# A change to a kernel

A Trainium2 kernel in raw Bass. Each change is traced through the code before it is run; then its result is given, and at the end why.

## The inputs

From the reference program:

~~~python
kernel_name = 'mk_gnn_preln_d4_gnn_r8_73d48a'
~~~

The reference program's inputs, by name, type and shape:

~~~text
x: float32 [6250, 64]
src: int32 [200000]
dst: int32 [200000]
edge_attr_64: float32 [200000, 64]
edge_weight: float32 [200000]
L0_gnn_W1: float32 [64, 64]
L0_gnn_b1: float32 [64]
L0_gnn_W2: float32 [64, 64]
L0_gnn_b2: float32 [64]
L0_gnn_G1: float32 [64, 64]
L0_gnn_g1: float32 [64]
L0_gnn_G2: float32 [64, 64]
L0_gnn_g2: float32 [64]
L1_gnn_W: float32 [64, 64]
L1_gnn_b: float32 [64]
L2_gnn_W: float32 [64, 64]
L2_gnn_b: float32 [64]
L3_gnn_Wl0: float32 [64, 64]
L3_gnn_bl0: float32 [64]
L3_gnn_Wr0: float32 [64, 64]
L3_gnn_Wl1: float32 [64, 64]
L3_gnn_bl1: float32 [64]
L3_gnn_Wr1: float32 [64, 64]
~~~

## The kernel

This version passes the check below. Parts that the changes do not touch are left out, as marked.

~~~python
import concourse.bass as bass
from concourse import mybir
from contextlib import ExitStack
P = 128
N_NODES, N_EDGES, D = 6250, 200000, 64
NW = -(-N_NODES // P)
NWP = NW + NW % 2
NODES = NW * P
DUMMY = NODES - 1
CH = 512
R = 8
EDGES = -(-N_EDGES // (R * P)) * R * P
TILES = EDGES // P
# ... lines 14 to 16 left out
TSTEPS = TILES + NW - 1
R0 = 4
TURNS = TSTEPS // R
BLOCKS = NW * NW
BSTEPS = TILES + BLOCKS - 1
G = 4
UNITS = BSTEPS // G
# ... lines 24 to 30 stand in the diff
MW = D + 1
EPS = 1e-5
def ds(start, size):
    return bass.DynSlice(start, size)
def wait(eng, sem, value):
    if not isinstance(value, int) or value > 0:
        eng.wait_ge(sem, value)
def gnn_kernel(nc, x, edge_t, dst_tiles, src_tiles, src_rows, dst_rows, w_rows, w1g1, w2g2, b1g1, b2g2,
               w_gcn, w_l2, w_l0, w_r0, w_l1, w_r1, b_gcn, b_l2, b_l0, b_l1, out):
    f32, bf16, i32 = mybir.dt.float32, mybir.dt.bfloat16, mybir.dt.int32
    ALU, ACT, AX = mybir.AluOpType, mybir.ActivationFunctionType, mybir.AxisListType
    ctx = ExitStack()
    with ctx:
        def sb(name, shape, dt=f32):
            return ctx.enter_context(nc.sbuf_tensor(name, shape, dt))
        def sem(name):
# ... lines 47 to 53 stand in the diff
        ACC = sb("ACC", [P, NWP, MW])
        s12 = sb("s12", [P, 2 * WIDE])
        s1v, s2v = s12[:, 0:WIDE], s12[:, WIDE:2 * WIDE]
        S1 = s1v[:, 0:NWP * D].rearrange("p (a b) -> p a b", b=D)
        S2 = s2v[:, 0:NWP * D].rearrange("p (a b) -> p a b", b=D)
        count = sb("count", [P, NWP])
        scale1 = sb("scale1", [P, NWP])
        scale2 = sb("scale2", [P, NWP])
        scale3 = sb("scale3", [P, NWP])
# ... lines 63 to 70 left out
        laid = sb("laid", [P, 3 * TSTEPS])
        skey = laid[:, 0:TSTEPS]
        sget = laid[:, TSTEPS:2 * TSTEPS].bitcast(i32)
        swgt = laid[:, 2 * TSTEPS:3 * TSTEPS]
        hilo = sb("hilo", [P, 2 * TILES])
# ... lines 76 to 82 left out
        run = skey[:, 0:TILES]
# ... lines 84 to 87 left out
        ident = sb("ident", [P, P])
        before = sb("before", [P, P])
# ... lines 90 to 96 left out
        mark = sb("mark", [32, P])
        block_at = sb("block_at", [32, P])
        parts = sb("parts", [P, ROWS // 4 * 4 + TCH])
        wst_i = sb("wst_i", [NW, 4], i32)
        wst = sb("wst", [NW, 4])
# ... lines 102 to 107 stand in the diff
        w2s = sb("w2s", [P, P])
        b1s = sb("b1s", [P, 1])
        b2s = H[:, 0:CH // D, :].rearrange("p a b -> p (a b)")
        b2t = H[:, CH // D:2 * CH // D, :].rearrange("p a b -> p (a b)")
        b2u = H[:, 2 * CH // D:3 * CH // D, :].rearrange("p a b -> p (a b)")
# ... lines 113 to 117 left out
        ring = sb("ring", [P, (UNITS - UNITS0) * G])
# ... lines 119 to 129 left out
        got = sb("got", [P, 2, R, D])
        oh = sb("oh", [P, 2, R, P])
# ... lines 132 to 137 left out
        flat = recf.rearrange("p t k -> p (t k)")
        same = flat[:, 0:BSTEPS + 1]
        sums = flat[:, BSTEPS + 1:BSTEPS + 1 + 2 * G * P].rearrange("p (r j n) -> p r j n", r=2, j=G)
        bone = flat[:, BSTEPS + 1 + 2 * G * P:BSTEPS + 1 + 4 * G * P].bitcast(bf16).rearrange(
            "p (r n j) -> p r n j", r=2, j=2 * G)
        bkey = [slot_i[:, :].bitcast(bf16).rearrange("p (u j) -> p u j", j=2 * G),
                ring[:, :].bitcast(bf16).rearrange("p (u j) -> p u j", j=2 * G)]
# ... lines 145 to 153 stand in the diff
        s_v = sem("s_v")
        s_cnt, s_tot, s_wst, s_wind, s_wsum, s_win = (sem(n) for n in ("s_cnt", "s_tot", "s_wst", "s_wind", "s_wsum", "s_win"))
        s_slot, s_stg, s_sc = sem("s_slot"), sem("s_stg"), [sem(f"s_sc{i}") for i in range(2)]
        s_xc = [sem(f"s_xc{i}") for i in range(R0)]
        s_mm1, s_h1, s_mm2, s_sl, s_msg, s_oh0, s_scat, s_acc = (sem(n) for n in (
            "s_mm1", "s_h1", "s_mm2", "s_sl", "s_msg", "s_oh0", "s_scat", "s_acc"))
        s_dp, s_do, s_dm = sem("s_dp"), sem("s_do"), sem("s_dm")
# ... lines 161 to 180 stand in the diff
        LINEARS = [1, 1, 2, 2]
        def load(eng, ap, top):
            _, values = nc.values_load_multi_w_load_instructions(
                ap, engines=[eng.engine], min_val=0, max_val=top,
                skip_runtime_bounds_check_because="counts of windows that have begun, the first of which always has, and steps at which they begin")
            return values
        def windows(eng, tab, s, n):
# ... lines 188 to 193 stand in the diff
            sp.dma_start(drow_i, dst_rows).then_inc(s_rows, 16)
            sp.dma_start(wrow, w_rows).then_inc(s_rows, 16)
            sp.dma_start(X[:, :, :], x).then_inc(s_x, 16)
            sp.dma_start(dtile_i, dst_tiles).then_inc(s_dt, 16)
            sp.dma_start(stile_i, src_tiles).then_inc(s_st, 16)
            sp.dma_start(w1s[:, :, :], w1g1.rearrange("p (h n) -> p h n", h=2)).then_inc(s_w, 16)
            sp.dma_start(b2s, b2g2).then_inc(s_w, 16)
            for to, of in [(w2s, w2g2), (b1s, b1g1)] + list(
                    zip(wns, (w_gcn, w_l2, w_l0, w_r0, w_l1, w_r1))) + list(zip(bns, (b_gcn, b_l2, b_l0, b_l1))):
                sp.dma_start(to[:, :], of).then_inc(s_w, 16)
            sp.wait_ge(s_win, 1)
            def chunk(s, u, w):
                c = less(s, w, CHUNKS - 1)
                wait(sp, s_mm1, s - R0 + 1)
                sp.dma_start(xs[:, u, :], edge_t[ds(c, 1), :, :].rearrange("a p e -> (a p) e")).then_inc(s_xc[u], 16)
# ... lines 209 to 213 left out
            for p in range(2):
                sp.wait_ge(s_sc[p], 16 * R * (TILES // R // 2))
            sp.wait_ge(s_kept, 1)
            sp.dma_start(rec[:, :, :], records.rearrange("(p t) k -> p t k", p=P)).then_inc(s_rec, 16)
            for k in range(2):
                sp.wait_ge(s_tab, k + 1)
                sp.dma_start(table.rearrange("(w p) f -> p w f", p=P), S1[:, 0:NW, :]).then_inc(s_tst, 16)
                rows = sget if k == 1 else dget
# ... lines 222 to 250 stand in the diff
            sp.dma_start(out[full * P:N_NODES, :], X[0:N_NODES - full * P, full, :]).then_inc(s_out, 16)
            sp.wait_ge(s_out, 32)
        @block.gpsimd
        def _(pool):
# ... lines 255 to 261 left out
            nc.gpsimd.memset(ident[:, :], 0.0).then_inc(s_pc, 1)
# ... lines 263 to 269 left out
            def scatter(i, p):
# ... lines 271 to 273 left out
                nc.gpsimd.tensor_copy(idx_s[:, p, :], slot_i[:, ds(t * R, R)]).then_inc(s_stg, 1)
                nc.gpsimd.tensor_copy(rec_s[:, p, :, :], rec[:, ds(t * R, R), :]).then_inc(s_stg, 1)
                pool.wait_ge(s_stg, t * 2 + 2)
                pool.sem_inc(s_begun, 1)
# ... lines 278 to 285 left out
            def gather(k, i, p):
                pool.wait_ge(s_idx[p], (i + (k * (TURNS // 2) + 1)) * 16)
                pool.sem_inc(s_begun, 1)
                for u in range(R):
                    pool.indirect_dma_start(got[:, p, u, :], None, table,
                                            bass.IndirectOffsetOnAxis(ap=idx_s[:, p, u:u + 1], axis=0)).then_inc(s_g[p], 16)
# ... lines 292 to 299 left out
        def _(act):
# ... lines 301 to 305 left out
            def silu1(s, u):
                act.wait_ge(s_mm1, s + 1)
                wait(act, s_mm2, s - 1)
                nc.scalar.activation(h1[:, u, :].rearrange("p (a b) -> p a b", a=2), ps[:, 2 * u:2 * u + 2, 0:CH // 2],
                                     ACT.Silu, bias=b1s[:, 0:1]).then_inc(s_h1, 1)
            def gate(s, u):
                act.wait_ge(s_mm2, s + 1)
                wait(act, s_msg, s - 1)
                v = ps[:, 4 + u, :].rearrange("p (q d) -> p q d", q=QT)
                nc.scalar.activation(sl[:, u, :, :], v[:, :, 0:D], ACT.Silu)
                nc.scalar.activation(th[:, u, :, :], v[:, :, D:2 * D], ACT.Tanh, scale=0.5).then_inc(s_sl, 1)
# ... lines 317 to 326 left out
            def linear(k):
                for g, pairs in enumerate(GROUPS):
                    for o in range(LINEARS[k]):
                        at_n[0] += 1
# ... lines 331 to 349 stand in the diff
                    if k < 2:
                        act.wait_ge(s_var, 3 + 2 * k)
                        sc = scale1 if k == 0 else scale2
                        nc.scalar.activation(sc[:, :], sc[:, :], ACT.Sqrt).then_inc(s_std, 1)
                if k == 0:
                    linear(0)
                    for g in range(0, BSTEPS, SPAN):
                        act.wait_ge(s_pl, g // SPAN + 1)
                        m = min(SPAN, BSTEPS - g)
# ... lines 359 to 377 stand in the diff
        @block.tensor
        def _(pe):
            pe.wait_ge(s_const, 6)
            pe.wait_ge(s_cnt, 1)
            nc.tensor.matmul(ps[:, 0, 0:NW], before[:, :], cnt[:, 0, :], start=True, stop=False)
            nc.tensor.matmul(ps[:, 0, 0:NW], ones[:, :], cex[:, 0, :], start=False, stop=True).then_inc(s_tot, 1)
            def blocks(i, p, first, last):
                pe.wait_ge(s_hp, i * 2 + (p + 1))
                for u in range(R):
                    ins = nc.tensor.matmul(ps[0:NW, 3, 0:NW], hone[:, p, 0, u, :], hone[:, p, 1, u, :], start=first and u == 0,
                                           stop=last and u == R - 1, skip_group_check=True)
                ins.then_inc(s_hm, 1)
# ... lines 390 to 398 left out
            for w in range(NW):
                ins = nc.tensor.matmul(ps[0:32, 0, 0:P], bhi[:, w, :], blo[:, w, :], start=w == 0, stop=w == NW - 1)
            ins.then_inc(s_bhm, 1)
            pe.wait_ge(s_pre, 1)
            nc.tensor.matmul(ps[0:32, 0, P:P + 1], before[0:32, 0:32], part[0:32, 0:1], start=True, stop=True).then_inc(s_prem, 1)
            for n, steps in enumerate((CSTEPS, TSTEPS, TSTEPS)):
                pe.wait_ge(s_wind, n + 1)
                nc.tensor.matmul(ps[0:1, 3, 0:NW], wst[:, 1:2], ident[0:NW, 0:NW], start=True, stop=True)
                for j in range(0, steps, 512):
                    m = min(512, steps - j)
                    last = nc.tensor.matmul(ps[0:1, 4 + j // 512, 0:m], ones[0:NW, 0:1], s2v[0:NW, TILES + j:TILES + j + m],
                                            start=True, stop=True)
                last.then_inc(s_wsum, 1)
# ... lines 412 to 414 left out
            def up(s, u):
                wait(pe, s_h1, s - 1)
                pe.wait_ge(s_xc[u], 16 * (s // R0 + 1) if isinstance(s, int) else (s - u) * (16 // R0) + 16)
                for h in range(2):
                    last = nc.tensor.matmul(ps[:, 2 * (u % 2) + h, 0:CH // 2], w1s[:, h, :],
                                            xs[:, u, :], start=True, stop=True)
                last.then_inc(s_mm1, 1)
            def mid(s, u):
# ... lines 423 to 425 left out
                for q in range(QT):
                    last = nc.tensor.matmul(ps[:, 4 + u, q * P:(q + 1) * P], h1[:, u, q * P:(q + 1) * P], w2s[:, :],
                                            start=False, stop=q == QT - 1)
                last.then_inc(s_mm2, 1)
            def scat(s, u):
# ... lines 431 to 433 left out
                for q in range(QT):
                    last = nc.tensor.matmul(ps[:, 6 + u, 0:MW], oh0[:, u, q, :], msg[:, u, q, :],
# ... lines 436 to 452 left out
            def degree(i, p, first, last):
                pe.wait_ge(s_do, i * 2 + (p + 1))
                for u in range(R):
                    ins = nc.tensor.matmul(ps[:, 7, 0:NW], ohd[:, u, :], ohw[:, u, :], start=first and u == 0,
                                           stop=last and u == R - 1, skip_group_check=True)
                ins.then_inc(s_dm, 1)
            at_n, ev_n = [0], [0]
            def linear(k):
                ws = {0: [0], 1: [1], 2: [2, 3], 3: [4, 5]}[k]
# ... lines 462 to 464 left out
                def turn(g):
                    for o in range(n_op):
                        for j, pair in enumerate(GROUPS[g]):
                            last = nc.tensor.transpose(ps[:, 2 * (g % 2) + o, j * P:(j + 1) * P],
                                                       srcs[o][:, 2 * pair:2 * pair + 2, :].rearrange("p a b -> p (a b)"),
                                                       ident[:, :])
                        last.then_inc(s_tp, 1)
                turn(0)
                for g in range(len(GROUPS)):
# ... lines 474 to 479 left out
                    for j in range(len(GROUPS[g])):
                        for o in range(n_op):
                            last = nc.tensor.matmul(ps[:, 4 + g % 2, j * P:(j + 1) * P], at[:, g % 2, o, j * P:(j + 1) * P],
                                                    wns[ws[o]][:, :], start=o == 0, stop=o == n_op - 1)
                    last.then_inc(s_y, 1)
# ... lines 485 to 491 stand in the diff
                ins.then_inc(s_mm, 1)
            def layout():
                pe.wait_ge(s_cast, 1)
                for k in range(3):
                    if k == 2:
                        pe.wait_ge(s_te, 1)
                    for c in range(TCH):
                        m = min(P, TILES - c * P)
                        last = nc.tensor.transpose(ps[0:m, 4 * (k % 2) + c // 4, c % 4 * P:c % 4 * P + P],
                                                   recf[:, c * P:c * P + m, k], ident[:, :])
                    last.then_inc(s_tr, 1)
                pe.wait_ge(s_te, 3)
                pe.wait_ge(s_ex, 1)
                for j in range(0, BSTEPS, 512):
                    m = min(512, BSTEPS - j)
                    last = nc.tensor.matmul(ps[:, j // 512, 0:m], ones[0:32, :], same[0:32, j:j + m], start=True, stop=True)
                last.then_inc(s_exm, 1)
                n_ex, n_sel = 1, 0
                for steps, keys in ((BSTEPS, 2), (TSTEPS, 3)):
                    for g in range(0, steps, SPAN):
# ... lines 512 to 514 left out
                        rows = 32 if keys == 2 else NW
                        nc.tensor.matmul(ps[:, 6, 0:m], ones[0:rows, :], tmp[3][0:rows, 0:m], start=True, stop=True).then_inc(s_exm, 1)
                        for c in range(TCH):
# ... lines 518 to 520 left out
                            for k in range(keys):
                                last = nc.tensor.matmul(ps[:, k, 0:m], tt[0:r, k, c, :], sel[0:r, c % 2, 0:m],
                                                        start=c == 0, stop=c == TCH - 1, skip_group_check=True)
                            last.then_inc(s_selm, 1)
            def unit(n, v):
                pe.wait_ge(s_bo, n + 1)
                wait(pe, s_bs, n * G - G)
                for j in range(G):
                    ins = nc.tensor.matmul(ps[:, 4 + v % 2, j * P:(j + 1) * P], bone[:, v % 2, :, j], bone[:, v % 2, :, G + j],
                                           start=True, stop=True)
                ins.then_inc(s_bm, 1)
# ... lines 532 to 538 left out
            with pe.Fori(1, DEGREE_TURNS // 2, 1) as i:
                for p in range(2):
# ... lines 541 to 543 left out
                    degree(i, p, False, p == 1)
            with pe.Fori(DEGREE_TURNS // 2, TURNS // 2, 1) as i:
# ... lines 546 to 548 left out
                add_up(1, 0, p)
            with pe.Fori(1, TURNS // 2, 1) as i:
                for p in range(2):
                    add_up(1, i, p)
# ... lines 553 to 574 stand in the diff
            chain = [0]
            def link(ins):
                chain[0] += 1
                ins.then_inc(s_v, 1)
                dve.wait_ge(s_v, chain[0])
# ... lines 580 to 582 left out
            link(V.tensor_single_scalar(tmp_i, srow_i, 7, op=ALU.logical_shift_right))
# ... lines 584 to 591 left out
            def tally(key):
                n = count_n[0]
                with dve.Fori(0, NW, 1) as w:
                    V.tensor_scalar(mask, key, wcol[:, ds(w, 1)], None, ALU.is_equal, ALU.add,
                                    accum_out=cnt[:, n, ds(w, 1)]).then_inc(s_v, 1)
# ... lines 597 to 599 left out
                V.tensor_tensor_scan(cex[:, n, 1:NW], ones[:, 0:NW - 1], cnt[:, n, 0:NW - 1], 0.0,
                                     ALU.mult, ALU.add).then_inc(s_cnt, 1)
# ... lines 602 to 606 left out
            with dve.Fori(0, NW, 1) as w:
                n0 = chain[0]
                V.tensor_scalar(mask, hi_f[:, :], wcol[:, ds(w, 1)], None, ALU.is_equal).then_inc(s_v, 1)
                dve.wait_ge(s_v, w * 3 + (n0 + 1))
                V.tensor_tensor_scan(run, ones[:, 0:1].broadcast_to([P, TILES]), mask, base[:, ds(w, 1)],
                                     ALU.mult, ALU.add).then_inc(s_v, 1)
# ... lines 613 to 672 left out
            for n, (bank, shift, last) in enumerate(((2, 9, CHUNKS - 1), (2, 7, TILES - 1), (1, 7, TILES - 1))):
# ... lines 674 to 683 left out
                tab = (dwin_c, dwin_t, swin_t)[n]
                for j in range(0, steps, 512):
                    m = min(512, steps - j)
                    ins = V.tensor_single_scalar(tab[:, j:j + m], ps[0:1, 4 + j // 512, 0:m], -1.0, op=ALU.add)
# ... lines 688 to 787 left out
            def degree(i, p):
                t = i * 2 + p
                wait(dve, s_dm, t)
                wide = lambda v, n: v.rearrange("p (r a) -> p r a", a=1).broadcast_to([P, R, n])
                V.tensor_tensor(ohd, iota_q.broadcast_to([P, R, P]), wide(lo_f[:, ds(t * R, R)], P), ALU.is_equal)
                V.tensor_tensor(ohw[:, :, :], wcol[:, :].rearrange("p (a n) -> p a n", a=1).broadcast_to([P, R, NW]),
                                wide(hi_f[:, ds(t * R, R)], NW), ALU.is_equal).then_inc(s_dp, 1)
                dve.wait_ge(s_dp, t + 1)
                V.tensor_tensor(ohw[:, :, :], ohw[:, :, :], wide(wgt[:, ds(t * R, R)], NW), ALU.mult).then_inc(s_do, 1)
# ... lines 797 to 825 left out
            def layout():
                dve.wait_ge(s_rec, 16)
                for k in range(2):
                    ins = V.tensor_copy(recf[:, :, k:k + 1], rec[:, :, k:k + 1])
# ... lines 830 to 845 left out
                for j in range(0, BSTEPS, 512):
                    m = min(512, BSTEPS - j)
                    ins = V.tensor_scalar(same[:, j:j + m], ps[:, j // 512, 0:m], -1.0, 1.0, ALU.mult, ALU.add)
                link(ins)
                n_ex, n_sel = 1, 0
                t_tile, t_a, t_b, t_rows = tmp[0:4]
                a_i, b_i = t_a.bitcast(i32), t_b.bitcast(i32)
                for steps, keys in ((BSTEPS, 2), (TSTEPS, 3)):
                    for g in range(0, steps, SPAN):
# ... lines 855 to 857 left out
                        if keys == 2:
                            V.tensor_tensor(*spanned(t_rows[0:32, 0:m], block_at, g // P, m // P)).then_inc(s_ex, 1)
# ... lines 860 to 863 left out
                        else:
                            V.tensor_scalar(t_rows[0:NW, 0:m], iota[0:NW, g:g + m], wst[:, 1:2], None, ALU.is_ge).then_inc(s_ex, 1)
# ... lines 866 to 870 left out
                        for c in range(TCH):
                            wait(dve, s_selm, n_sel - 1)
                            n_sel += 1
                            V.tensor_scalar(sel[:, c % 2, 0:m], t_tile[:, 0:m], parts[:, col + c:col + c + 1], None,
                                            ALU.is_equal).then_inc(s_sel, 1)
                        if keys == 2:
# ... lines 877 to 883 left out
                            for k, window in ((0, t_b), (1, t_a)):
                                u = 0
                                while u < m // G:
                                    u0 = g // G + u
                                    tab = int(u0 >= UNITS0)
                                    n = min(m // G - u, (UNITS if tab else UNITS0) - u0)
                                    to = bkey[tab][:, u0 - tab * UNITS0:u0 - tab * UNITS0 + n, G * k:G * k + G]
                                    by = lambda v: v[:, u * G:(u + n) * G].rearrange("p (u j) -> p u j", j=G)
                                    ins = V.scalar_tensor_tensor(out=to, in0=by(window), scalar=-float(P), in1=by(ps[:, k, :]),
                                                                 op0=ALU.mult, op1=ALU.add)
                                    u += n
                            link(ins)
# ... lines 896 to 911 stand in the diff
                            link(V.tensor_scalar(t_a[:, 0:m], t_a[:, 0:m], -float(P), None, ALU.mult))
                            dve.wait_ge(s_selm, n_sel)
                            V.tensor_tensor(skey[:, g:g + m], ps[:, 0, 0:m], t_a[:, 0:m], ALU.add)
                            V.tensor_copy(sget[:, g:g + m], ps[:, 1, 0:m])
                            link(V.tensor_copy(swgt[:, g:g + m], ps[:, 2, 0:m]))
                V.tensor_copy(bone_iota, iota[:, 0:P].rearrange("p (n a) -> p n a", a=1).broadcast_to([P, P, 2 * G]))
                link(V.memset(sums[:, 1, G - 1:G, :], 0.0))
            def unit_ones(n, v, tab):
                wait(dve, s_bm, n - 1)
# ... lines 921 to 1009 stand in the diff
            V.memset(scale3[:, 0:1], 0.0).then_inc(s_op, 1)
            sc1 = lambda ww, nw: scale1[:, ww].rearrange("p (w a) -> p w a", a=1).broadcast_to([P, nw, D])
            products(lambda ww, nw, y: V.tensor_tensor(S1[:, ww, :], y, sc1(ww, nw), ALU.mult))
            V.tensor_copy(ACC[:, :, 0:D], S1[:, :, :]).then_inc(s_tab, 1)
            layout()
            spread(0)
            link(V.tensor_tensor(S1[:, :, :], ACC[:, :, 0:D], bc(scale1), ALU.mult))
            link(V.tensor_tensor(S1[:, :, :], S1[:, :, :], bias(bns[0], NWP), ALU.add))
            link(V.scalar_tensor_tensor(out=X[:, :, :], in0=S1[:, :, :], scalar=0.0, in1=X[:, :, :],
                                        op0=ALU.max, op1=ALU.add))
            layernorm()
            dve.wait_ge(s_dm, DEGREE_TURNS)
# ... lines 1022 to 1025 left out
            V.tensor_copy(ACC[:, :, 0:D], S1[:, :, :]).then_inc(s_tab, 1)
            spread(1)
            V.tensor_tensor(S1[:, :, :], ACC[:, :, 0:D], bc(scale2), ALU.mult).then_inc(s_op, 1)
            dve.wait_ge(s_op, 2)
            link(V.tensor_tensor(X[:, :, :], X[:, :, :], bias(bns[1], NWP), ALU.add))
            products(lambda ww, nw, y: V.tensor_tensor(X[:, ww, :], X[:, ww, :], y, ALU.add))
            layernorm()
            link(V.tensor_scalar(scale3[:, :], count[:, :], 1.0, None, ALU.max))
            link(V.reciprocal(scale3[:, :], scale3[:, :]))
# ... lines 1035 to 1049 stand in the diff
            link(V.tensor_scalar(H[:, :, :], S2[:, :, :], 0.0, None, ALU.max))
            V.memset(mean[:, 0:1], 0.0).then_inc(s_tab, 1)
            means(1)
            link(V.tensor_tensor(X[:, :, :], X[:, :, :], bias(bns[3], NWP), ALU.add))
            products(lambda ww, nw, y: V.tensor_tensor(X[:, ww, :], X[:, ww, :], y, ALU.add))
            V.memset(mean[:, 0:1], 0.0).then_inc(s_fin, 1)
def kernel(**inputs):
# ... lines 1057 to 1068 left out
    def rows(b):
# ... lines 1070 to 1103 left out
    return run(nc, [sent], core_ids=[0]).results[0]["out_0"]
~~~

## The check

Each version is built for the chip and then run in the instruction-level simulator with its race detector on. The run must end, and the outputs must be finite and agree with the reference within bounds. A version can fail by a data race, a semaphore race, a deadlock, NaN or inf, wrong values, a read of memory that it has not written, or a refusal by the build. The simulator fills memory that was never written with NaN and refuses most reads of bytes that still belong to an earlier tile.

## Change 1, to the kernel above

~~~diff
--- before.py
+++ after.py
@@ -24,7 +24,10 @@
 UNITS0 = TILES // R // 2 * 4
 ROWS = BSTEPS // P
 SPAN = 512
+DG = NW // 4
+PIECES = [6] * 7 + [7]
 TCH = -(-TILES // P)
+SPARE = (DG + 1) * NW * P * 4
 OVER = 65536 // NW + 1
 DEGREE_TURNS = TILES // R
 WIDE = 3328
@@ -47,7 +50,7 @@
             return ctx.enter_context(nc.semaphore(name))
         records = nc.dram_tensor("records", (EDGES, 4), i32).ap()
         table = nc.dram_tensor("table", (NODES, D), f32).ap()
-        dense = nc.dram_tensor("dense", ((NW + 2) * P * NW, P), f32).ap()
+        dense = nc.dram_tensor("dense", (SPARE + (2 * G + 1) * P * 4, P), f32).ap()
         places = nc.dram_tensor("places", (1, BSTEPS), i32).ap()
         X = sb("X", [P, NWP, D])
         H = sb("H", [P, NWP, D])
@@ -102,6 +105,7 @@
         wbeg = [sb(f"wbeg{i}", [1, NW], i32) for i in range(2)]
         dwin_c = sb("dwin_c", [1, CSTEPS], i32)
         place_s = dwin_c[:, 0:6 * G]
+        place_p = dwin_c[:, 6 * G:12 * G]
         dwin_t = sb("dwin_t", [1, TSTEPS], i32)
         swin_t = sb("swin_t", [1, TSTEPS], i32)
         w1s = sb("w1s", [P, 2, P])
@@ -145,9 +149,8 @@
         tt = s12[:, 0:3 * TCH * P].rearrange("p (k c e) -> p k c e", k=3, c=TCH)
         sel = s12[:, 3 * TCH * P:3 * TCH * P + 2 * SPAN].rearrange("p (r n) -> p r n", r=2)
         tmp = [H[:, SPAN // D * i:SPAN // D * (i + 1), :].rearrange("p a b -> p (a b)") for i in range(6)]
-        HALF = NW // 2 + 1
-        strips = [(flat[:, 0:HALF * P], flat[:, HALF * P:NW * P]),
-                  (laid[:, 0:HALF * P], hilo[:, 0:(NW - HALF) * P])]
+        pieces = [flat[:, 0:6 * SPAN], flat[:, 6 * SPAN:12 * SPAN], hilo[:, 0:6 * SPAN], laid[:, 0:7 * SPAN]]
+        agg_t = ring[0:D, 2 * SPAN:3 * SPAN]
         ps = ctx.enter_context(nc.psum_tensor("ps", [P, 8, 512], f32))
         s_w, s_x, s_dt, s_st, s_rows = sem("s_w"), sem("s_x"), sem("s_dt"), sem("s_st"), sem("s_rows")
         s_const, s_pc = sem("s_const"), sem("s_pc")
@@ -161,20 +164,20 @@
         s_rec = sem("s_rec")
         s_idx, s_g = ([sem(f"{n}{i}") for i in range(2)] for n in ("s_idx", "s_g"))
         s_oh, s_mm, s_add = sem("s_oh"), sem("s_mm"), [sem(f"s_add{i}") for i in range(R)]
-        s_wt = sem("s_wt")
         s_key, s_lay, s_lay2, s_kept = sem("s_key"), sem("s_lay"), sem("s_lay2"), sem("s_kept")
         s_hp, s_hm, s_bh, s_bhm, s_pre, s_prem = (sem(n) for n in ("s_hp", "s_hm", "s_bh", "s_bhm", "s_pre", "s_prem"))
         s_cast, s_tr, s_te, s_ex, s_exm, s_sel, s_selm = (sem(n) for n in (
             "s_cast", "s_tr", "s_te", "s_ex", "s_exm", "s_sel", "s_selm"))
-        s_pl, s_pld, s_pls = sem("s_pl"), [sem(f"s_pld{i}") for i in range(2)], sem("s_pls")
+        s_pl, s_pld, s_pls, s_ppls, s_gw = sem("s_pl"), [sem(f"s_pld{i}") for i in range(2)], sem("s_pls"), sem("s_ppls"), sem("s_gw")
         s_bo, s_bm, s_bs, s_bw = sem("s_bo"), sem("s_bm"), sem("s_bs"), [sem(f"s_bw{i}") for i in range(2)]
-        s_strip, s_pd, s_pe = [sem(f"s_strip{i}") for i in range(2)], sem("s_pd"), sem("s_pe")
-        s_fetched = sem("s_fetched")
+        s_piece, s_pd, s_gs, s_gt, s_gb = [sem(f"s_piece{i}") for i in range(4)], sem("s_pd"), sem("s_gs"), sem("s_gt"), sem("s_gb")
+        s_fetched, s_turned = sem("s_fetched"), sem("s_turned")
         s_begun, s_placed = sem("s_begun"), sem("s_placed")
         s_var, s_std = sem("s_var"), sem("s_std")
         s_op, s_tp, s_at, s_y, s_ev = sem("s_op"), sem("s_tp"), sem("s_at"), sem("s_y"), sem("s_ev")
         s_tab, s_tst, s_fin, s_out = sem("s_tab"), sem("s_tst"), sem("s_fin"), sem("s_out")
         block = ctx.enter_context(nc.Block())
+        FETCHES = DEGREE_TURNS // 2 + TURNS // 2 + 1
         N_WEIGHTS = 4 + 6 + 4
         PASSES = 4
         GROUPS = [list(range(g, min(g + 4, NWP // 2))) for g in range(0, NWP // 2, 4)]
@@ -188,6 +191,18 @@
             return load(eng, tab[0:1, ds(s, n)], NW - 1)
         def less(a, b, top):
             return nc.s_assert_within(a - b, 0, top, skip_runtime_bounds_check_because="each step goes to a window or to a tile, and window w begins w steps or more after the first")
+        def fetch(eng, to, s, n, count):
+            eng.dma_start(to[0:1, 0:count * G], places[0:1, ds(n * G, count * G)]).then_inc(s, 16)
+        def fetched(eng, s, m):
+            eng.wait_ge(s, m * 16 + 16)
+            eng.sem_inc(s_fetched, 1)
+        def write(eng, table_s, n, v, parity, half):
+            slot = (v + parity) % 2
+            at_rows = load(eng, table_s[0:1, v * G + 2 * half:v * G + 2 * half + 2], SPARE + 2 * G * P * 4 - 1)
+            eng.wait_ge(s_bs, n * G + (2 * half + 2))
+            for j in range(2):
+                eng.dma_start(dense[ds(at_rows[j], P * 4), :].rearrange("(p s) n -> p (s n)", p=P)[:, 0:P],
+                              sums[:, slot, 2 * half + j, :]).then_inc(s_bw[slot], 16)
         @block.sync
         def _(sp):
             sp.dma_start(srow_i, src_rows).then_inc(s_rows, 16)
@@ -222,29 +237,64 @@
                 def stage(i, p):
                     wait(sp, s_mm, k * TURNS + i * 2 + p - 1)
                     sp.dma_start(idx_s[:, p, :], rows[:, ds((i * 2 + p) * R, R)]).then_inc(s_idx[p], 16)
-                for p in range(2):
-                    stage(0, p)
-                with sp.Fori(1, TURNS // 2, 1) as i:
+                def turn(i, units, number, last=False):
+                    if units:
+                        first, count = units
+                        fetch(sp, place_p, s_ppls, first, count)
+                    stage(i, 1)
+                    if units:
+                        fetched(sp, s_ppls, number)
+                        for v in range(count // 2):
+                            write(sp, place_p, first + v, v, 1, 1)
+                    if not last:
+                        stage(i + 1, 0)
+                    if units:
+                        for v in range(count // 2, count):
+                            write(sp, place_p, first + v, v, 1, 1)
+                stage(0, 0)
+                stage(0, 1)
+                stage(1, 0)
+                last = DEGREE_TURNS // 2
+                if k == 0:
                     for p in range(2):
-                        stage(i, p)
+                        sp.wait_ge(s_pld[p], 16 * ((-(-BSTEPS // SPAN) + 1 - p) // 2))
+                    fetch(sp, place_p, s_ppls, 0, 1)
+                    sp.wait_ge(s_ppls, 16)
+                    write(sp, place_p, 0, 0, 0, 1)
+                    with sp.Fori(1, last, 1) as i:
+                        turn(i, (i * 4 - 3, 4), i)
+                    stage(last, 1)
+                    fetch(sp, place_p, s_ppls, UNITS0 - 3, 2)
+                    sp.wait_ge(s_ppls, 16 * (last + 1))
+                    for v in range(2):
+                        write(sp, place_p, UNITS0 - 3 + v, v, 1, 1)
+                    stage(last + 1, 0)
+                    for i in range(last + 1, TURNS // 2):
+                        turn(i, None, 0, i == TURNS // 2 - 1)
+                else:
+                    with sp.Fori(1, TURNS // 2 - 1, 1) as i:
+                        turn(i, (i * 6 + (UNITS0 - 7), 6), i + last)
+                    turn(TURNS // 2 - 1, (UNITS - 7, 6), TURNS // 2 - 1 + last, True)
+                    fetch(sp, place_p, s_ppls, UNITS - 1, 1)
+                    sp.wait_ge(s_ppls, 16 * FETCHES)
+                    write(sp, place_p, UNITS - 1, 0, 1, 1)
             for r in range(2):
                 sp.wait_ge(s_bw[r], 16 * G * (UNITS // 2))
             sp.wait_ge(s_tab, 3)
-            def strip(kk, w, r):
-                if not isinstance(w, int) or w > 1:
-                    sp.wait_ge(s_pd, w + (NW * kk - 1))
-                elif kk:
-                    sp.wait_ge(s_pd, NW - w)
-                rows = dense[ds(w * (P * NW), P * NW), :].rearrange("(p s) n -> p (s n)", p=P)
-                sp.dma_start(strips[r][0], rows[:, 0:HALF * P]).then_inc(s_strip[r], 16)
-                sp.dma_start(strips[r][1], rows[:, HALF * P:NW * P]).then_inc(s_strip[r], 16)
+            def group(kk, g, n):
+                for q, size in enumerate(PIECES):
+                    m = n * 8 + q
+                    wait(sp, s_pd, m - 3)
+                    rows = dense[ds(g * (NW * P * 4) + 6 * q * P * 4, size * P * 4), :].rearrange("(s p w) n -> p s (w n)", p=P, w=4)
+                    cols = SPAN if isinstance(g, int) is False or g < DG else P
+                    sp.dma_start(pieces[q % 4][:, 0:size * cols].rearrange("p (s n) -> p s n", s=size),
+                                 rows[:, :, 0:cols]).then_inc(s_piece[q % 4], 16)
             for kk in range(2):
-                strip(kk, 0, 0)
-                strip(kk, 1, 1)
-                strip(kk, 2, 0)
-                with sp.Fori(1, NW // 2, 1) as i:
-                    strip(kk, i * 2 + 1, 1)
-                    strip(kk, i * 2 + 2, 0)
+                first = kk * (DG + 1)
+                group(kk, 0, first)
+                with sp.Fori(1, DG, 1) as g:
+                    group(kk, g, g + first)
+                group(kk, DG, DG + first)
             sp.wait_ge(s_fin, 1)
             full = N_NODES // P
             sp.dma_start(out[0:full * P, :].rearrange("(w p) f -> p w f", p=P), X[:, 0:full, :]).then_inc(s_out, 16)
@@ -331,19 +381,12 @@
                         act.wait_ge(s_tp, at_n[0])
                         n = len(pairs) * P
                         nc.scalar.activation(at[:, g % 2, o, 0:n], ps[:, 2 * (g % 2) + o, 0:n], ACT.Copy).then_inc(s_at, 1)
-            def write(n, q):
-                slot = n % 2 if isinstance(n, int) else (q // G + 1) % 2
-                at_rows = load(act, place_s[0:1, q:q + G], (NW + 1) * P * NW - 1)
-                act.wait_ge(s_bs, n * G + G)
-                for j in range(G):
-                    act.dma_start(dense[ds(at_rows[j], P * NW), :].rearrange("(p s) n -> p (s n)", p=P)[:, 0:P],
-                                  sums[:, slot, j, :]).then_inc(s_bw[slot], 16)
-            def writes(n, count, m):
-                act.dma_start(place_s[0:1, 0:count * G], places[0:1, ds(n * G - G, count * G)]).then_inc(s_pls, 16)
-                act.wait_ge(s_pls, m * 16 + 16)
+            def weigh(i, p):
+                act.wait_ge(s_g[p], i * (16 * R) + 16 * R * (TURNS // 2 + 1))
                 act.sem_inc(s_fetched, 1)
-                for v in range(count):
-                    write(n - 1 + v, v * G)
+                for u in range(R):
+                    ins = nc.scalar.activation(got[:, p, u, :], got[:, p, u, :], ACT.Copy, scale=swgt[:, ds((i * 2 + p) * R + u, 1)])
+                ins.then_inc(s_gw, 1)
             for k in range(PASSES):
                 if k < 3:
                     std(2 + 2 * k if k < 2 else 6)
@@ -359,19 +402,35 @@
                         act.dma_start(places[0:1, g:g + m], tmp[4 + g // SPAN % 2][0:1, 0:m].bitcast(i32)).then_inc(s_pld[g // SPAN % 2], 16)
                     for p in range(2):
                         act.wait_ge(s_pld[p], 16 * ((-(-BSTEPS // SPAN) + 1 - p) // 2))
-                    act.dma_start(place_s[0:1, G:4 * G], places[0:1, 0:3 * G]).then_inc(s_pls, 16)
+                    last = DEGREE_TURNS // 2
+                    fetch(act, place_s, s_pls, 0, 1)
                     act.wait_ge(s_pls, 16)
-                    for v in range(3):
-                        write(v, (v + 1) * G)
-                    with act.Fori(1, DEGREE_TURNS // 2, 1) as i:
-                        writes(i * 4, 4, i)
+                    write(act, place_s, 0, 0, 0, 0)
+                    with act.Fori(1, last, 1) as i:
+                        fetch(act, place_s, s_pls, i * 4 - 3, 4)
+                        fetched(act, s_pls, i)
+                        for v in range(4):
+                            write(act, place_s, i * 4 - 3 + v, v, 1, 0)
+                    fetch(act, place_s, s_pls, UNITS0 - 3, 2)
+                    act.wait_ge(s_pls, 16 * (last + 1))
+                    for v in range(2):
+                        write(act, place_s, UNITS0 - 3 + v, v, 1, 0)
                 elif k == 1:
+                    for p in range(2):
+                        weigh(0, p)
                     with act.Fori(1, TURNS // 2, 1) as i:
-                        writes(i * 6 + (UNITS0 - 6), 6, i + (DEGREE_TURNS // 2 - 1))
-                    last = DEGREE_TURNS // 2 + TURNS // 2 - 1
-                    act.dma_start(place_s[0:1, 0:G], places[0:1, BSTEPS - G:BSTEPS]).then_inc(s_pls, 16)
-                    act.wait_ge(s_pls, last * 16 + 16)
-                    write(UNITS - 1, 0)
+                        n = i * 6 + (UNITS0 - 7)
+                        fetch(act, place_s, s_pls, n, 6)
+                        weigh(i, 0)
+                        fetched(act, s_pls, i + last)
+                        for v in range(3):
+                            write(act, place_s, n + v, v, 1, 0)
+                        weigh(i, 1)
+                        for v in range(3, 6):
+                            write(act, place_s, n + v, v, 1, 0)
+                    fetch(act, place_s, s_pls, UNITS - 1, 1)
+                    act.wait_ge(s_pls, 16 * FETCHES)
+                    write(act, place_s, UNITS - 1, 0, 1, 0)
                     linear(k)
                 else:
                     linear(k)
@@ -485,7 +544,10 @@
                 ev_n[0] += len(GROUPS)
             def add_up(k, i, p):
                 pe.wait_ge(s_oh, i * 2 + (k * TURNS + p + 1))
-                pe.wait_ge(s_g[p], i * (16 * R) + 16 * R * (k * (TURNS // 2) + 1))
+                if k == 0:
+                    pe.wait_ge(s_g[p], i * (16 * R) + 16 * R)
+                else:
+                    pe.wait_ge(s_gw, i * 2 + (p + 1))
                 for u in range(R):
                     ins = nc.tensor.matmul(ps[:, 2 * p + u // 4, D * (u % 4):D * (u % 4 + 1)], oh[:, p, u, :], got[:, p, u, :],
                                            start=True, stop=True)
@@ -553,22 +615,29 @@
                     for v in range(3):
                         unit(i * 6 + (UNITS0 - 6 + 3 * p + v), p + v)
             linear(1)
-            def strip(kk, w, r, m):
-                pe.wait_ge(s_strip[r], m * 32 + 32 * (kk * (NW // 2 + 1 - r) + 1))
-                wait(pe, s_pe, w + (NW * kk - 1))
-                for v in range(NW):
-                    of = strips[r][v // HALF]
-                    v0 = v % HALF * P
-                    ins = nc.tensor.matmul(ps[:, 6 + r, 0:D], of[:, v0:v0 + P], H[:, v, :], start=v == 0, stop=v == NW - 1)
-                ins.then_inc(s_pd, 1)
+            def group(kk, g, n):
+                cols = SPAN if not isinstance(g, int) or g < DG else P
+                for q, size in enumerate(PIECES):
+                    pe.wait_ge(s_piece[q % 4], n * 32 + (16 * (q // 4) + 16))
+                    if q == 0:
+                        wait(pe, s_gs, n)
+                    for v in range(size):
+                        ins = nc.tensor.matmul(ps[0:D, 6, 0:cols], H[:, 6 * q + v, :], pieces[q % 4][:, v * cols:(v + 1) * cols],
+                                               start=q + v == 0, stop=6 * q + v == NW - 1, skip_group_check=True)
+                    ins.then_inc(s_pd, 1)
+                pe.wait_ge(s_gs, n + 1)
+                wait(pe, s_gb, n)
+                pe.sem_inc(s_turned, 1)
+                for j in range(cols // P):
+                    ins = nc.tensor.transpose(ps[:, 7, j * D:(j + 1) * D], agg_t[:, j * P:(j + 1) * P], ident[0:D, 0:D])
+                ins.then_inc(s_gt, 1)
             for kk in range(2):
                 pe.wait_ge(s_tab, 3 + kk)
-                strip(kk, 0, 0, 0)
-                strip(kk, 1, 1, 0)
-                strip(kk, 2, 0, 1)
-                with pe.Fori(1, NW // 2, 1) as i:
-                    strip(kk, i * 2 + 1, 1, i)
-                    strip(kk, i * 2 + 2, 0, i + 1)
+                first = kk * (DG + 1)
+                group(kk, 0, first)
+                with pe.Fori(1, DG, 1) as g:
+                    group(kk, g, g + first)
+                group(kk, DG, DG + first)
                 linear(2 + kk)
         @block.vector
         def _(dve):
@@ -896,16 +965,22 @@
                             spare_i, spare = sel[:, 0, 0:m].bitcast(i32), sel[:, 1, 0:m]
                             link(V.tensor_copy(spare_i, iota[:, 0:m]))
                             link(V.tensor_single_scalar(spare_i, spare_i, 2 * G - 1, op=ALU.bitwise_and))
-                            link(V.tensor_copy(spare, spare_i))
+                            link(V.tensor_single_scalar(spare, spare_i, 4.0 * P, op=ALU.mult))
                             place = tmp[4 + g // SPAN % 2]
-                            link(V.scalar_tensor_tensor(out=t_a[:, 0:m], in0=t_a[:, 0:m], scalar=float(P * NW), in1=t_b[:, 0:m],
+                            four_i, four = t_rows[:, 0:m].bitcast(i32), t_tile[:, 0:m]
+                            link(V.tensor_copy(four_i, t_a[:, 0:m]))
+                            link(V.tensor_single_scalar(four_i, four_i, 2, op=ALU.logical_shift_right))
+                            link(V.tensor_copy(four, four_i))
+                            link(V.scalar_tensor_tensor(out=t_a[:, 0:m], in0=four, scalar=float(4 * P * NW - 4), in1=t_a[:, 0:m],
                                                         op0=ALU.mult, op1=ALU.add))
-                            link(V.scalar_tensor_tensor(out=t_a[:, 0:m], in0=t_a[:, 0:m], scalar=-float(NW * P * NW), in1=spare,
+                            link(V.scalar_tensor_tensor(out=t_a[:, 0:m], in0=t_b[:, 0:m], scalar=float(4 * P), in1=t_a[:, 0:m],
+                                                        op0=ALU.mult, op1=ALU.add))
+                            link(V.scalar_tensor_tensor(out=t_a[:, 0:m], in0=t_a[:, 0:m], scalar=-float(SPARE), in1=spare,
                                                         op0=ALU.add, op1=ALU.subtract))
                             link(V.tensor_tensor(t_rows[:, 0:m], same[:, g + 1:g + 1 + m], t_a[:, 0:m], ALU.mult))
                             link(V.tensor_tensor(t_a[:, 0:m], t_a[:, 0:m], t_rows[:, 0:m], ALU.subtract))
                             wait(dve, s_pld[g // SPAN % 2], g // SPAN // 2 * 16)
-                            V.scalar_tensor_tensor(out=place[:, 0:m].bitcast(i32), in0=t_a[:, 0:m], scalar=float(NW * P * NW),
+                            V.scalar_tensor_tensor(out=place[:, 0:m].bitcast(i32), in0=t_a[:, 0:m], scalar=float(SPARE),
                                                    in1=spare, op0=ALU.add, op1=ALU.add).then_inc(s_pl, 1)
                             dve.wait_ge(s_pl, g // SPAN + 1)
                         else:
@@ -921,89 +996,84 @@
                 V.tensor_tensor(bone[:, v % 2, :, :], bone_iota,
                                 bkey[tab][:, ds(n - tab * UNITS0, 1), :].broadcast_to([P, P, 2 * G]),
                                 ALU.is_equal).then_inc(s_bo, 1)
-            def unit_add(n, v):
+            def unit_wait(n, v):
                 dve.wait_ge(s_bm, n + 1)
                 if isinstance(n, int):
                     wait(dve, s_bw[v % 2], n // 2 * (16 * G))
                 else:
                     dve.wait_ge(s_bw[v % 2], (n - (v % 2)) * (8 * G))
-                for j in range(G):
-                    wait(dve, s_bs, n * G + j)
-                    prev = sums[:, v % 2, j - 1, :] if j else sums[:, (v + 1) % 2, G - 1, :]
-                    V.scalar_tensor_tensor(out=sums[:, v % 2, j, :], in0=prev, scalar=same[:, ds(n * G + j, 1)],
-                                           in1=ps[:, 4 + v % 2, j * P:(j + 1) * P], op0=ALU.mult, op1=ALU.add).then_inc(s_bs, 1)
-            def unit(n, v, tab):
-                unit_ones(n, v, tab)
-                if not isinstance(n, int) or n:
-                    unit_add(n - 1, v + 1)
+            def unit_step(n, v, j):
+                wait(dve, s_bs, n * G + j)
+                prev = sums[:, v % 2, j - 1, :] if j else sums[:, (v + 1) % 2, G - 1, :]
+                V.scalar_tensor_tensor(out=sums[:, v % 2, j, :], in0=prev, scalar=same[:, ds(n * G + j, 1)],
+                                       in1=ps[:, 4 + v % 2, j * P:(j + 1) * P], op0=ALU.mult, op1=ALU.add).then_inc(s_bs, 1)
             def spread(k):
-                tab = swin_t if k == 1 else dwin_t
+                tab_of = swin_t if k == 1 else dwin_t
                 key = skey if k == 1 else dkey
                 def onehot(i, p):
                     t = i * 2 + p
                     wait(dve, s_mm, k * TURNS + i * 2 + p - 1)
                     wide = lambda v: v.rearrange("p (r a) -> p r a", a=1).broadcast_to([P, R, P])
-                    ins = V.tensor_tensor(oh[:, p, :, :], iota_q.broadcast_to([P, R, P]), wide(key[:, ds(t * R, R)]),
-                                          ALU.is_equal)
-                    if k == 1:
-                        ins.then_inc(s_wt, 1)
-                        dve.wait_ge(s_wt, t + 1)
-                        ins = V.tensor_tensor(oh[:, p, :, :], oh[:, p, :, :], wide(swgt[:, ds(t * R, R)]), ALU.mult)
-                    ins.then_inc(s_oh, 1)
-                def add(i, p):
+                    V.tensor_tensor(oh[:, p, :, :], iota_q.broadcast_to([P, R, P]), wide(key[:, ds(t * R, R)]),
+                                    ALU.is_equal).then_inc(s_oh, 1)
+                def add(i, p, n=None, units=(), tab=0):
                     t = i * 2 + p
                     turn = i * 2 + (k * TURNS + p + 1)
                     if not isinstance(i, int):
                         turn = dve.snap(turn)
-                    w = windows(dve, tab, t * R, R)
+                    w = windows(dve, tab_of, t * R, R)
                     dve.wait_ge(s_mm, turn)
+                    share = -(-R // len(units)) if units else R
                     for u in range(R):
+                        v = u // share
+                        if units and u % share == 0:
+                            unit_ones(n + v, units[v], tab)
+                            if not isinstance(n, int) or n + v:
+                                unit_wait(n + v - 1, units[v] + 1)
                         wait(dve, s_add[u - 1], turn if u else turn - 1)
                         to = ACC[:, ds(w[u], 1), 0:D].rearrange("p a b -> p (a b)")
                         V.tensor_tensor(to, to, ps[:, 2 * p + u // 4, D * (u % 4):D * (u % 4 + 1)], ALU.add).then_inc(s_add[u], 1)
+                        if units and (not isinstance(n, int) or n + v):
+                            unit_step(n + v - 1, units[v] + 1, u % share)
+                            last = u == R - 1 or u % share == share - 1
+                            for j in range(u % share + 1, G if last else 0):
+                                unit_step(n + v - 1, units[v] + 1, j)
                 onehot(0, 0)
                 onehot(0, 1)
                 if k == 0:
-                    unit(0, 0, 0)
+                    add(0, 0, 0, (0, 1))
                     degree(0, 0)
-                    unit(1, 1, 0)
-                add(0, 0)
-                if k == 0:
-                    unit(2, 0, 0)
-                    unit(3, 1, 0)
-                    degree(0, 1)
                     with dve.Fori(1, DEGREE_TURNS // 2, 1) as i:
-                        n = i * 4
                         onehot(i, 0)
-                        unit(n, 0, 0)
-                        add(i - 1, 1)
-                        unit(n + 1, 1, 0)
+                        add(i - 1, 1, i * 4 - 2, (0, 1))
+                        degree(i - 1, 1)
+                        onehot(i, 1)
+                        add(i, 0, i * 4, (0, 1))
                         degree(i, 0)
-                        onehot(i, 1)
-                        unit(n + 2, 0, 0)
-                        add(i, 0)
-                        unit(n + 3, 1, 0)
-                        degree(i, 1)
-                    with dve.Fori(DEGREE_TURNS // 2, TURNS // 2, 1) as i:
+                    last = DEGREE_TURNS // 2
+                    onehot(last, 0)
+                    add(last - 1, 1, last * 4 - 2, (0, 1))
+                    degree(last - 1, 1)
+                    onehot(last, 1)
+                    add(last, 0)
+                    with dve.Fori(last + 1, TURNS // 2, 1) as i:
                         onehot(i, 0)
                         add(i - 1, 1)
                         onehot(i, 1)
                         add(i, 0)
+                    add(TURNS // 2 - 1, 1)
                 else:
+                    add(0, 0)
                     with dve.Fori(1, TURNS // 2, 1) as i:
                         n = i * 6 + (UNITS0 - 6)
                         onehot(i, 0)
-                        unit(n, 0, 1)
-                        add(i - 1, 1)
-                        unit(n + 1, 1, 1)
-                        unit(n + 2, 0, 1)
+                        add(i - 1, 1, n, (0, 1, 2), 1)
                         onehot(i, 1)
-                        unit(n + 3, 1, 1)
-                        add(i, 0)
-                        unit(n + 4, 0, 1)
-                        unit(n + 5, 1, 1)
-                    unit_add(UNITS - 1, UNITS - 1)
-                add(TURNS // 2 - 1, 1)
+                        add(i, 0, n + 3, (3, 4, 5), 1)
+                    add(TURNS // 2 - 1, 1)
+                    unit_wait(UNITS - 1, 1)
+                    for j in range(G):
+                        unit_step(UNITS - 1, 1, j)
                 dve.wait_ge(s_add[R - 1], (k + 1) * TURNS)
             link(V.tensor_scalar(scale3[:, :], count[:, :], 1.0, None, ALU.add))
             degrees(scale1, scale3[:, :])
@@ -1035,15 +1105,21 @@
             V.memset(S1[:, NW:NWP, :], 0.0).then_inc(s_tab, 1)
             dve.wait_ge(s_tab, 3)
             def means(kk):
-                def window(w, r):
-                    dve.wait_ge(s_pd, w + (NW * kk + 1))
-                    V.tensor_scalar(S1[:, ds(w, 1), :].rearrange("p a b -> p (a b)"), ps[:, 6 + r, 0:D], scale3[:, ds(w, 1)],
-                                    None, ALU.mult).then_inc(s_pe, 1)
-                window(0, 0)
-                with dve.Fori(0, NW // 2, 1) as i:
-                    window(i * 2 + 1, 1)
-                    window(i * 2 + 2, 0)
-                dve.wait_ge(s_pe, NW * (kk + 1))
+                def group(g, n):
+                    ws = 4 if not isinstance(g, int) or g < DG else 1
+                    dve.wait_ge(s_pd, n * 8 + 8)
+                    wait(dve, s_gt, n)
+                    V.tensor_copy(agg_t[:, 0:ws * P], ps[0:D, 6, 0:ws * P]).then_inc(s_gs, 1)
+                    dve.wait_ge(s_gt, n + 1)
+                    V.tensor_tensor(S1[:, ds(g * 4, ws), :], ps[:, 7, 0:ws * D].rearrange("p (w d) -> p w d", d=D),
+                                    scale3[:, ds(g * 4, ws)].rearrange("p (w a) -> p w a", a=1).broadcast_to([P, ws, D]),
+                                    ALU.mult).then_inc(s_gb, 1)
+                first = kk * (DG + 1)
+                group(0, first)
+                with dve.Fori(1, DG, 1) as g:
+                    group(g, g + first)
+                group(DG, DG + first)
+                dve.wait_ge(s_gb, first + DG + 1)
                 V.memset(mean[:, 0:1], 0.0).then_inc(s_op, 1)
             means(0)
             products(lambda ww, nw, y: V.tensor_tensor(S2[:, ww, :], y, bias(bns[2], nw), ALU.add))
~~~

### Trace

1. Hunks in order.
   - Constants: `DG`, `PIECES`, `SPARE` added; `dense` gets a new row layout and size.
   - `place_p` takes `dwin_c[24:48]`.
   - `strips` becomes four `pieces` (two in `flat`, one each in `hilo` and `laid`) plus `agg_t` in `ring`.
   - Semaphores: `s_wt`, `s_strip`, `s_pe` go; `s_ppls`, `s_gw`, `s_piece`, `s_gs`, `s_gt`, `s_gb`, `s_turned` come.
   - Helpers `fetch`, `fetched`, `write`: each unit's writes are split between ACT (half 0) and SP (half 1).
   - SP: index staging is interleaved with writes; `group` replaces `strip`.
   - ACT: `weigh` scales `got` in place for k=1.
   - PE: `add_up` waits `s_gw` for k=1; `group` uses banks 6 and 7.
   - DVE: the place formula, the split unit steps, the `spread` order, and `means`.

2. Constants: NW=49, NWP=50, TILES=1568, TSTEPS=1616, TURNS=202, BSTEPS=3968, UNITS=992, UNITS0=392, DEGREE_TURNS=196. DG=12 and PIECES sums to 49. SPARE=13*49*512=326144. `dense` has SPARE+9*512 rows, and the load bound SPARE+4095 plus a 512-row slice ends inside it.

3. Does the place formula match the reader? `four=t_a>>2`, and `four*(4*P*NW-4)+t_a` gives four*25088+(w%4). Then `t_b*512` adds the source window. A write touches rows at+4p. The reader's `(s p w) n -> p s (w n)` takes rows s*512+4p+w from base g*25088, so they agree. Group 12 holds only w=48, hence column block 0, and `cols` is P there; unwritten rows are not read. When the next step is the same block, `t_a` becomes zero and the place is SPARE+512*(step&7). All values stay below 2^24. `four_i` uses `t_rows` before its rewrite, and each op is in `link`.

4. Do spare writes collide in DRAM? Steps 8 apart share a spare row and the same `sums` slot. Unit n waits `s_bw[n%2]` for 64*(n//2), so unit n-2 has landed in full, both halves. Later increments cannot arrive early, because those writes need `s_bs`. Two issuing queues therefore leave the wait unambiguous.

5. Unit coverage on ACT and SP. k=0: unit 0; 4i-3..4i for i=1..97 gives 1..388; then 389, 390. k=1: 6i+385.. gives 391..990 for i=1..100; then 991. First units 4i-3, 389, 6i+385 and 991 are odd, and `parity` 1 gives slot 1. Unit 0 uses slot 0.
   Fetch totals: 1+97+1=99 in k=0, matching `16*(last+1)`; k=1 trip i waits 16*(i+99); the last wait is 200=FETCHES. SP's unrolled turn 100 uses number 198, waiting 199*16. Both engines increment `s_fetched`, but no printed line waits on it.

6. Staging order: three stages up front, then (i,1) and (i+1,0). k=0: the loop reaches (97,1),(98,0); then (98,1),(99,0); then turns 99 and 100, the latter without a successor. k=1: loop to 99, then turn 100 with `last`. Every pair occurs once. Stage (i+1,0) waits `s_mm` for add_up(i,0), so `idx_s` and `got` of that slot are free, including of ACT's in-place scaling.

7. DVE steps. `add(0,0,0,(0,1))` makes ones 0 and 1 and steps unit 0. Trip i of k=0 makes 4i-2,4i-1 and 4i,4i+1; the tail makes 390,391 and steps 389,390. k=1 starts with ones 392 and step 391. With share 4, steps 0..3 spread over u. With share 3, u=0,1,2 does steps 0,1,2 then 3; the last share does 0,1 then 2,3. Degree runs (0,0), then (i-1,1),(i,0), then (97,1): 196 in all.

8. Can the four engines wait in a ring in k=1? PE does add_up(i,0), three units, add_up(i,1), three units. DVE step 6i+387 needs unit 6i+385's writes. ACT issues its half after weigh(i,0), whose indices were staged after add_up(i-1,0). SP issues its half after stage(i,1), which needs add_up(i-1,1), already passed by DVE. Step 6i+390 needs 6i+388: ACT's half follows weigh(i,1), and SP's follows add_up(i,0). Neither depends on the later step. The final unit 991 waits for 989, then both queues write it.

9. k=0: `add(i,0)` now waits `s_mm` before `unit_ones(4i)`. Would PE wait for those ones first? The PE lines for k=0 are left out. The printed k=1 loop has add_up before its units; with that order trip 1 runs: add_up(0,1), units 2,3, degree, add_up(1,0). SP's units 1,2 come from steps in `add(0,1)`, and step 3 needs unit 1, already written. No printed line shows a cycle, so the question remains a residual risk.

10. `weigh`: `s_g[p]` waits 128*(102+i), k=0 having given 101*128. The in-place Copy with a [P,1] fp32 scale is legal. ACT is strict FIFO by the Trainium skill's PSUM page, and the increment sits on the last activation. `s_gw` reaches 2i+p+1 in PE's order. Removing `s_wt` removes only the wait around the deleted multiply.

11. Piece space: `flat` reached 6272 in the old strips, and now 6144; `hilo` 3072 of 3136; `laid` 3584 of 4848; `ring` columns 1024..1536 of 2400. `laid` now overlaps the front of `swgt`. Its ACT reads precede `s_gw`, then `s_mm`, `s_add`, DVE and `s_tab` 3, on which SP waits. The `ring` keys were last read by DVE itself before `means`.

12. Groups: piece m waits `s_pd` m-3, meaning m-4 is consumed. Each slot gets two DMAs per group, so 32n+16 and 32n+32 match PE's waits; kk=1 continues with n=13. The product `H.T @ piece` is 64x512 fp32, exactly one bank, with one `start` at q+v=0.
    DVE copies bank 6 after 8n+8. PE's next group waits `s_gs` n+1 before rewriting bank 6. Transposes into bank 7 wait for `s_gs` n+1 and `s_gb` n. DVE's rewrite of `agg_t` waits `s_gt` n. Bank 7 is read only after `s_gt` n+1. Every same-bank pair is ordered.
    The scaled result takes one PSUM input and a broadcast `scale3`; ds(48,1) serves window 48.

13. PSUM in `spread`: step reads alternate banks 4 and 5, and PE's unit n+2 waits `s_bs` for 4(n+1). `add` reads banks 0..1 or 2..3, and the next one-hot for that half is issued after those reads.

14. Weighing: no printed line leaves a fault. The riskiest new access is the DVE rewrite of `sums` under two writer queues, closed by `wait(dve, s_bw[v % 2], n // 2 * (16 * G))` and its loop form. The unseen k=0 PE order is the main uncertainty, with a hang as its form. The forecast is a pass.

Verdict before the run: it passes the check (chance of passing: 80 in 100).

### Result

The version passed the check.

## Why change 1 passed

A near version failed with a data race:

~~~text
RaceCondition: Single-core race (core 0)
WRITE(dense) without proper synchronization with prior op WRITE(dense) that updates s_bw0 to 32, but this WRITE only waited on s_bw0 >= 0. Both are SDMA packets (numbered per (queue, engine) ring, over the whole run, in the order their producers registered them): prior is packets on HWDGE queue of Activation (qActDynamicHW) engines 0,1,2,3,4,5,6,7,8,9,10,11,12,13,14,15 (#10 on engine 0); current is packets on HWDGE queue of Activation (qActDynamicHW) engines 0,1,2,3,4,5,6,7,8,9,10,11,12,13,14,15 (#13 on engine 0): the two DMAs spray these bytes over their engines differently (or the simulator  [cut]
[cut]
~~~

From that version to this one:

~~~diff
--- before.py
+++ after.py
@@ -199,5 +199,5 @@
         def write(eng, table_s, n, v, parity, half):
             slot = (v + parity) % 2
-            at_rows = load(eng, table_s[0:1, v * G + 2 * half:v * G + 2 * half + 2], SPARE + 2 * G - 1)
+            at_rows = load(eng, table_s[0:1, v * G + 2 * half:v * G + 2 * half + 2], SPARE + 2 * G * P * 4 - 1)
             eng.wait_ge(s_bs, n * G + (2 * half + 2))
             for j in range(2):
@@ -966,5 +966,5 @@
                             link(V.tensor_copy(spare_i, iota[:, 0:m]))
                             link(V.tensor_single_scalar(spare_i, spare_i, 2 * G - 1, op=ALU.bitwise_and))
-                            link(V.tensor_copy(spare, spare_i))
+                            link(V.tensor_single_scalar(spare, spare_i, 4.0 * P, op=ALU.mult))
                             place = tmp[4 + g // SPAN % 2]
                             four_i, four = t_rows[:, 0:m].bitcast(i32), t_tile[:, 0:m]
~~~

The weak place is the spare region of `dense`, which takes every running sum that is not yet a block's last. Each `write` covers the 128 rows at, at+4, ..., at+508. In the near version `link(V.tensor_copy(spare, spare_i))` put spare slots one row apart, so steps four apart, in neighbouring units, shared 127 rows.

The message reports two writes to `dense` on the Activation queue: the prior raises `s_bw0` to 32, and the current one waited only for `s_bw0 >= 0`. Likely these are step 1 (unit 0, ending its first half) and step 5 (unit 1), at `SPARE`+1 and `SPARE`+5. Unit 1's sums wait on `s_bw1`, and the Trainium skill's DMA page states that a shared queue does not order two writes.

Here `link(V.tensor_single_scalar(spare, spare_i, 4.0 * P, op=ALU.mult))` spaces the slots by 512 rows, so the eight are disjoint. The new bound, `SPARE + 2 * G * P * 4 - 1`, admits the larger starts; `dense` has SPARE+4608 rows and the highest slot ends at SPARE+4096. A slot returns after eight steps, two units later, with the same semaphore, and `wait(dve, s_bw[v % 2], n // 2 * (16 * G))` or its loop form holds that unit until the earlier writes land. The deciding rule is in the code (row stride and slot spacing), the skill page (no queue order) and the message.

On a chip. No chip run of this version is shown, and a pass in the simulator leaves that open.

The trace in hindsight. The forecast was right. Steps 2 to 4 decided it: 512-row slots, a table of SPARE+4608 rows, and reuse eight steps apart behind the `s_bw` wait. Step 4 examined only the return of one slot; that steps fewer than eight apart stay disjoint follows from step 3's "SPARE+512*(step&7)" but was never tested against a write's 512-row reach, which is the near version's fault. Step 14 named the reuse of `sums` as riskiest instead of the spare rows. Step 9 guessed at the unseen PE order for k=0; the pass settles its doubt about a hang in the simulator.

To carry over. When a change makes each DMA write a strided set of rows in a scratch area, compare the spacing of scratch slots with the whole reach of one write, and check that for any two overlapping writes a wait on the earlier one's completion semaphore holds back the later one until the earlier has landed.
